# A change to a kernel

A Trainium2 kernel in Tile for eight cores. Each change is traced through the code before it is run; then its result is given, and at the end why.

## The inputs

From the reference program:

~~~python
kernel_name = 'mk_adj_resnorm_d1_adj_r2_cd0312'
_drawn_inputs = setup_float32
def setup_float32(seed: int=0):
    np.random.seed(seed)
    _w = jnp.asarray
    def _rec_inputs():
        import jax
        import jax.numpy as jnp
        _gk = jax.random.key(0)
        x = -0.000929 + 1 * jax.random.normal(jax.random.fold_in(_gk, 1), (2048, 256), jnp.float32)
        _a = jax.random.bernoulli(jax.random.fold_in(_gk, 2), 0.00390625, (2048, 2048))
        _af = _a.astype(jnp.float32)
        _af = _af * jax.random.uniform(jax.random.fold_in(_gk, 3), (2048, 2048), jnp.float32, 0.05, 5.22011)
        adj = _af
        return (x, adj)
    x, adj = _rec_inputs()
    def _L0_gnn_setup():
        import jax, jax.numpy as jnp
        import numpy as np
        N = 1024
        HID = 256
        H = 8
        key = jax.random.key(0)
        ks = jax.random.split(key, 8)
        x = jax.random.normal(ks[0], (N, HID), dtype=jnp.float32)
        sp = jax.random.normal(ks[1], (N, N), dtype=jnp.float32)
        zero_mask = jax.random.uniform(ks[2], (N, N)) < 0.2
        spatial_encoding = jnp.where(zero_mask, 0.0, sp)
        edge_encoding = jax.random.normal(ks[3], (N, N), dtype=jnp.float32)
        s = 1.0 / np.sqrt(HID)
        Wq = jax.random.normal(ks[4], (HID, HID * H), dtype=jnp.float32) * s
        Wk = jax.random.normal(ks[5], (HID, HID * H), dtype=jnp.float32) * s
        Wv = jax.random.normal(ks[6], (HID, HID * H), dtype=jnp.float32) * s
        Wout = jax.random.normal(ks[7], (HID * H, HID), dtype=jnp.float32) * (1.0 / np.sqrt(HID * H))
        return {'x': x, 'spatial_encoding': spatial_encoding, 'edge_encoding': edge_encoding, 'Wq': Wq, 'Wk': Wk, 'Wv': Wv, 'Wout': Wout}
    _L0_gnn_all = _L0_gnn_setup()
    _L0_gnn_in = {k: v for k, v in _L0_gnn_all.items() if k in ('Wq', 'Wk', 'Wv', 'Wout')}
    del _L0_gnn_all
    return {'x': x, 'adj': adj, 'L0_gnn_Wq': _L0_gnn_in['Wq'], 'L0_gnn_Wk': _L0_gnn_in['Wk'], 'L0_gnn_Wv': _L0_gnn_in['Wv'], 'L0_gnn_Wout': _L0_gnn_in['Wout']}
def setup_float32(seed=0):
    import zlib
    import numpy as np
    out = dict(_drawn_inputs(seed))
    spreads = {}
    factors = {}
    for name, (base, spread) in spreads.items():
        noise = np.random.default_rng([zlib.crc32(name.encode()), seed]).standard_normal(out[name].shape)
        drawn = base * np.exp(spread * noise) if base else spread * noise
        out[name] = jnp.asarray(drawn.astype(out[name].dtype))
    for name, factor in factors.items():
        out[name] = (out[name] * factor).astype(out[name].dtype)
    return out
def setup_inputs():
    return {k: jnp.asarray(v).astype(jnp.bfloat16) for k, v in setup_float32(0).items()}
~~~

## The kernel

This version passes the check below.

~~~python
from contextlib import ExitStack
from concourse import mybir
from concourse.masks import make_identity
CORES = ("core_a", "core_b", "hbm")
BF = mybir.dt.bfloat16
F32 = mybir.dt.float32
ALU = mybir.AluOpType
ACTF = mybir.ActivationFunctionType
AX = mybir.AxisListType
PE = mybir.EngineType.PE
DVE = mybir.EngineType.DVE
ACT = mybir.EngineType.Activation
def input_shard_spec():
    return {
        "x": (CORES, None),
        "adj": (CORES, None),
        "L0_gnn_Wout": (CORES, None),
    }
def kernel(tc, ins, outs):
    nc = tc.nc
    x, adj = ins["x"], ins["adj"]
    wq, wk, wv, wout = (ins["L0_gnn_W" + n] for n in ("q", "k", "v", "out"))
    out = outs[0]
    BLOCKS = [(0, 0, 4), (1, 0, 4), (2, 0, 4), (3, 0, 3), (3, 3, 1)]
    NB = 4
    with ExitStack() as st:
        const = st.enter_context(tc.sbuf_pool(name="const", bufs=1))
        work = st.enter_context(tc.sbuf_pool(name="work", bufs=2))
        loop = st.enter_context(tc.sbuf_pool(name="loop", bufs=4))
        ps = st.enter_context(tc.psum_pool(name="ps", bufs=4))
        pacc = st.enter_context(tc.psum_pool(name="pacc", bufs=1))
        st.enter_context(tc.manual_schedule(engines={PE, ACT, DVE}))
        nc.scalar.preload_act_table_set("natural_log_exp_and_others")
        ident = const.tile([128, 128], BF, name="ident")
        make_identity(nc, ident[:])
        xs = const.tile([128, 2, 256], BF, name="xs")
        nc.sync.dma_start(out=xs[:], in_=x.rearrange("(h p) k -> p h k", p=128))
        W = {n: const.tile([128, 2, 2048], BF, name="w" + n) for n in "kqv"}
        wdram = {"k": wk, "q": wq, "v": wv}
        def load_w(n, half):
            cols = slice(half * 1024, half * 1024 + 1024)
            nc.sync.dma_start(out=W[n][:, :, cols], in_=wdram[n].rearrange("(h p) c -> p h c", p=128)[:, :, cols])
        adjt = [const.tile([128, 2048], BF, name=f"adj{t}") for t in range(2)]
        load_w("k", 0)
        nc.sync.dma_start(out=adjt[0][:], in_=adj[0:128, :])
        load_w("k", 1)
        load_w("q", 0)
        load_w("q", 1)
        nc.sync.dma_start(out=adjt[1][:], in_=adj[128:256, :])
        load_w("v", 0)
        load_w("v", 1)
        wo = const.tile([128, 2, 256], BF, name="wo")
        nc.sync.dma_start(out=wo[:], in_=wout.rearrange("(h p) k -> p h k", p=128))
        xl = const.tile([64, NB, 256], BF, name="xl")
        nc.sync.dma_start(out=xl[:], in_=x.rearrange("(b w) k -> w b k", w=64))
        x16 = const.tile([16, 256], BF, name="x16")
        nc.sync.dma_start(out=x16[:], in_=x[240:256, :])
        zw = const.tile([128, 512], BF, name="zw")
        nc.vector.memset(zw[:], 0.0)
        eps = const.tile([128, 1], F32, name="eps")
        nc.vector.memset(eps[:], 1e-5)
        warm = ps.tile([128, 512], F32, name="warm", tag="s")
        for _ in range(8):
            nc.tensor.matmul(warm[:], zw[:, 0:128], zw[:], start=True, stop=True)
        sel = const.tile([128, 4, 64], BF, name="sel")
        nc.gpsimd.memset(sel[:], 0.0)
        s16 = const.tile([128, 16], BF, name="s16")
        with nc.allow_low_precision(reason="exact 0/1"):
            nc.vector.tensor_reduce(
                out=s16[:], in_=ident[:].rearrange("k (R p) -> k p R", p=16), axis=AX.X, op=ALU.add
            )
        for s in range(4):
            nc.gpsimd.tensor_copy(sel[:, s, 16 * s : 16 * s + 16], s16[:])
        xT = const.tile([128, 2, 256], BF, name="xT")
        pt = ps.tile([128, 2, 256], BF, name="pt", tag="s")
        for kc in range(2):
            for h in range(2):
                nc.tensor.transpose(pt[:, kc, h * 128 : h * 128 + 128], xs[:, h, kc * 128 : kc * 128 + 128], ident[:])
        nc.scalar.copy(xT[:], pt[:])
        wsend = const.tile([128, NB, 16, 64], BF, name="wsend")
        every = const.tile([128, NB, 8, 16, 64], BF, name="every")
        psend = W["k"][:].rearrange("p a (b d) -> p (a b) d", d=256)
        precv = const.tile([128, 16, 256], BF, name="precv")
        frecv = const.tile([128, 8, 256], BF, name="frecv")
        ysend = W["q"][0:64, 0, 0:1024].rearrange("p (b d) -> p b d", b=NB)
        yall = const.tile([64, NB, 8, 256], BF, name="yall")
        xres = const.tile([128, 256], BF, name="xres")
        QT = const.tile([128, 2, 16, 8, 16], BF, name="QT")
        KT = const.tile([128, 2, 8, 256], BF, name="KT")
        VT = const.tile([128, 2, 8, 256], BF, name="VT")
        V = const.tile([128, 16, 257], BF, name="V")
        nc.gpsimd.memset(V[:, :, 256:257], 1.0)
        wn, tts, nms = {}, {}, {}
        def gate_dve(t):
            tt = tts[t] = work.tile([128, 2048], BF, name="tt")
            nc.vector.tensor_scalar(tt[:], adjt[t][:], 0.0, -1.0e30, ALU.is_equal, ALU.mult)
            yield
            nc.vector.tensor_tensor(tt[:], tt[:], adjt[t][:], ALU.add)
            yield
            m1 = work.tile([128, 1024], BF, name="m1")
            nc.vector.tensor_tensor(m1[:], tt[:, 0:1024], tt[:, 1024:2048], ALU.max)
            nc.vector.tensor_tensor(m1[:, 0:512], m1[:, 0:512], m1[:, 512:1024], ALU.max)
            yield
            nc.vector.tensor_tensor(m1[:, 0:256], m1[:, 0:256], m1[:, 256:512], ALU.max)
            mx = work.tile([128, 1], F32, name="mx")
            nc.vector.tensor_reduce(out=mx[:], in_=m1[:, 0:256], axis=AX.X, op=ALU.max)
            nm = nms[t] = work.tile([128, 1], F32, name="nm")
            nc.vector.tensor_scalar(nm[:], mx[:], -5.0e5, -2.0, ALU.max, ALU.mult)
            yield
        def gate_exp(t):
            wn[t] = work.tile([128, 8, 256], BF, name="wn")
            nc.scalar.activation(
                out=wn[t][:], in_=tts[t][:].rearrange("n (r j) -> n j r", j=8), func=ACTF.Exp, bias=nms[t][:],
                scale=2.0,
            )
        def gate_transpose(t, g):
            pt = ps.tile([128, 8, 128], BF, name="ptw", tag="s")
            for c in range(8):
                mc = 8 * g + c
                nc.tensor.transpose(pt[:, c, :], wn[t][:, mc // 2, (mc % 2) * 128 : (mc % 2) * 128 + 128], ident[:])
            dst = wsend[:, 2 * t : 2 * t + 2, 8 * g : 8 * g + 8, :].rearrange("p b c w -> p c b w")
            src = pt[:].rearrange("p c (b w) -> p c b w", b=2)
            if g == 0:
                nc.vector.tensor_copy(dst, src)
            else:
                nc.scalar.copy(dst, src)
        def project(n, j, on_act):
            pp = ps.tile([128, 2, 256], F32, name="pp", tag="s")
            for dc in range(2):
                for kc in range(2):
                    nc.tensor.matmul(
                        pp[:, dc, :], W[n][:, kc, j * 256 + dc * 128 : j * 256 + dc * 128 + 128], xT[:, kc, :],
                        start=(kc == 0), stop=(kc == 1),
                    )
            if n == "q":
                dst = QT[:].rearrange("d c B R (l j) -> d c R B l j", j=8)[:, :, :, :, :, j]
                src = pp[:].rearrange("d c (R B l) -> d c R B l", R=8, B=16)
                nc.scalar.copy(dst[:, 0], src[:, 0])
                nc.vector.tensor_copy(dst[:, 1], src[:, 1])
            else:
                dst = (KT if n == "k" else VT)[:, :, j, :]
                if on_act:
                    nc.scalar.copy(dst, pp[:])
                else:
                    nc.vector.tensor_copy(dst, pp[:])
        def project_v2(mp):
            pp = ps.tile([128, 2, 256], F32, name="pv", tag="s")
            for h in range(2):
                for dc in range(2):
                    nc.tensor.matmul(
                        pp[:, h, :], VT[:, dc, mp, h * 128 : h * 128 + 128], wo[:, dc, :],
                        start=(dc == 0), stop=(dc == 1),
                    )
            if mp % 2:
                nc.scalar.copy(V[:, 2 * mp : 2 * mp + 2, 0:256], pp[:])
            else:
                nc.vector.tensor_copy(V[:, 2 * mp : 2 * mp + 2, 0:256], pp[:])
        with tc.collective(
            replica_groups=[list(range(8))], shared_outs=[every[:], precv[:], yall[:], frecv[:], xres[:]], sems=14
        ) as cc:
            sems = list(cc.sems)
            def send(out_ap, in_ap, acquire, **kw):
                sem = sems.pop(0)
                inc = cc.remote_dma_broadcast_einops(out_ap, in_ap, remote_sem=sem, **kw)
                cc.wait_inc(sem, inc, acquire=[acquire])
            def gather_w(b):
                send(
                    every[:, b].rearrange("p R c n -> p R (c n)"), wsend[:, b].rearrange("p c n -> p (c n)"),
                    every[:, b], repeat="R p e -> S p R e",
                )
            def layernorm(y, rows, dst):
                stt = work.tile([128, 6], F32, name="stt")
                nc.vector.bn_stats(stt[0:rows], y)
                mv = work.tile([128, 2], F32, name="mv")
                nc.vector.bn_aggr(mv[0:rows], stt[0:rows])
                yield
                ri = work.tile([128, 1], F32, name="ri")
                nc.scalar.activation(out=ri[0:rows], in_=mv[0:rows, 1:2], func=ACTF.Ln, bias=eps[0:rows], scale=1.0)
                nc.scalar.activation(out=ri[0:rows], in_=ri[0:rows], func=ACTF.Exp, scale=-0.5)
                yield
                nc.vector.tensor_scalar(dst, y, mv[0:rows, 0:1], ri[0:rows], ALU.subtract, ALU.mult)
            for j in range(8):
                project("k", j, True)
            for _ in gate_dve(0):
                pass
            gate_exp(0)
            for j in range(4):
                project("q", j, True)
            gate_transpose(0, 0)
            gate_transpose(0, 1)
            gather_w(0)
            gather_w(1)
            for j in range(4, 8):
                project("q", j, True)
            g1 = gate_dve(1)
            for j in range(8):
                project("v", j, j % 2 == 1)
                if j % 2 == 1:
                    next(g1)
            for mp in range(8):
                project_v2(mp)
                if mp == 2:
                    gate_exp(1)
            items = []
            for bi, (b, s0, ns) in enumerate(BLOCKS):
                per = 512 // (128 * ns) if ns in (1, 2, 4) else 1
                for m0 in range(0, 16, per):
                    items.append((bi, list(range(m0, m0 + per))))
            es, ptiles, accs = {}, {}, {}
            def scores(k):
                bi, mcs = items[k]
                b, s0, ns = BLOCKS[bi]
                n = 128 * ns
                sp = ps.tile([128, len(mcs), n], F32, name="sp", tag="s")
                for i, mc in enumerate(mcs):
                    for dc in range(2):
                        nc.tensor.matmul(
                            sp[:, i, :], KT[:, dc, mc // 2, (mc % 2) * 128 : (mc % 2) * 128 + 128],
                            QT[:, dc, 4 * b + s0 : 4 * b + s0 + ns].rearrange("d B R q -> d (B R q)"),
                            start=(dc == 0), stop=(dc == 1),
                        )
                e = es[k] = loop.tile([128, len(mcs), n], BF, name="e")
                nc.scalar.activation(out=e[:], in_=sp[:], func=ACTF.Exp, scale=1.0 / 16.0)
            def gate(k):
                bi, mcs = items[k]
                b, s0, ns = BLOCKS[bi]
                e = es.pop(k)
                p = ptiles[k] = loop.tile([128, len(mcs), ns, 8, 16], BF, name="p")
                if ns > 1:
                    for i, mc in enumerate(mcs):
                        nc.vector.tensor_tensor(
                            p[:, i], e[:, i].rearrange("m (s R q) -> m s R q", s=ns, R=8),
                            every[:, b, :, mc, 16 * s0 : 16 * (s0 + ns)].rearrange("m R (s q) -> m s R q", s=ns),
                            ALU.mult,
                        )
                else:
                    nc.vector.tensor_tensor(
                        p[:, :, 0], e[:].rearrange("m c (R q) -> m c R q", R=8),
                        every[:, b, :, mcs[0] : mcs[-1] + 1, 16 * s0 : 16 * s0 + 16].rearrange("m R c q -> m c R q"),
                        ALU.mult,
                    )
            def attend(k):
                bi, mcs = items[k]
                b, s0, ns = BLOCKS[bi]
                p = ptiles.pop(k)
                if mcs[0] == 0:
                    for s in range(ns):
                        accs[bi, s] = pacc.tile([128, 257], F32, name=f"acc{s0 + s}")
                for i, mc in enumerate(mcs):
                    for s in range(ns):
                        nc.tensor.matmul(
                            accs[bi, s][:], p[:, i, s].rearrange("m R q -> m (R q)"), V[:, mc, :],
                            start=(mc == 0), stop=(mc == 15),
                        )
            def finish(bi):
                b, s0, ns = BLOCKS[bi]
                B0 = 4 * b + s0
                rr = work.tile([128, 4], F32, name="rr")
                for s in range(ns):
                    nc.vector.tensor_scalar(rr[:, s : s + 1], accs[bi, s][:, 256:257], 1e-30, None, ALU.max)
                    nc.vector.reciprocal(rr[:, s : s + 1], rr[:, s : s + 1])
                    if s % 2 == 1:
                        for s_ in (s, s - 1):
                            dst, src = psend[:, B0 + s_, :], accs[bi, s_][:, 0:256]
                            if s_ % 2:
                                nc.scalar.activation(out=dst, in_=src, func=ACTF.Copy, scale=rr[:, s_ : s_ + 1])
                            else:
                                nc.vector.tensor_scalar(dst, src, rr[:, s_ : s_ + 1], None, ALU.mult)
                if ns % 2:
                    s = ns - 1
                    nc.vector.tensor_scalar(
                        psend[:, B0 + s, :], accs[bi, s][:, 0:256], rr[:, s : s + 1], None, ALU.mult
                    )
                if bi < len(BLOCKS) - 1:
                    send(
                        precv[:, B0 : B0 + ns].rearrange("p s d -> p (s d)"),
                        psend[:, B0 : B0 + ns].rearrange("p s d -> p (s d)"),
                        precv[:, B0 : B0 + ns], rearrange="R (S p) e -> S (R p) e",
                    )
                else:
                    send(frecv[:], psend[:, B0, :], frecv[:], repeat="R p f -> S p R f")
            def reduce_own(bi):
                b, s0, ns = BLOCKS[bi]
                rows = 16 * ns
                rs = ps.tile([64, 256], F32, name="rs", tag="s")
                for s in range(ns):
                    nc.tensor.matmul(
                        rs[:], sel[:, s, :], precv[:, 4 * b + s0 + s, :], start=(s == 0), stop=(s == ns - 1)
                    )
                yield
                y = work.tile([64, 256], F32, name="y")
                nc.vector.tensor_tensor(y[0:rows], rs[0:rows], xl[0:rows, b, :], ALU.add)
                yield from layernorm(y[0:rows], rows, ysend[0:rows, b, :])
                send(
                    yall[0:rows, b], ysend[0:rows, b, :], yall[0:rows, b], repeat="R p f -> S p R f",
                )
                nc.sync.dma_start(
                    out=out.rearrange("(R b w) d -> b w R d", R=8, b=NB)[b, 0:rows], in_=yall[0:rows, b]
                )
                yield
            LA = 3
            last_of, first_of = {}, {}
            for k, (bi, _) in enumerate(items):
                first_of.setdefault(bi, k)
                last_of[bi] = k
            for k in range(LA):
                scores(k)
                gate(k)
            side = None
            for k in range(len(items)):
                bi = items[k][0]
                if k + LA < len(items):
                    scores(k + LA)
                if k == last_of[bi]:
                    attend(k)
                    finish(bi)
                    if k + LA < len(items):
                        gate(k + LA)
                else:
                    if k + LA < len(items):
                        gate(k + LA)
                    attend(k)
                if k in (3, 4):
                    gate_transpose(1, k - 3)
                    if k == 4:
                        gather_w(2)
                        gather_w(3)
                        send(xres[:], x16[:], xres[:], repeat="R q d -> S (R q) d")
                if 1 <= bi < 4 and k - first_of[bi] == 6:
                    side = reduce_own(bi - 1)
                if side is not None:
                    next(side, None)
            for _ in reduce_own(3):
                pass
            fs = ps.tile([128, 256], F32, name="fs", tag="s")
            for r in range(8):
                nc.tensor.matmul(fs[:], ident[:], frecv[:, r, :], start=(r == 0), stop=(r == 7))
            y = work.tile([128, 256], F32, name="yf")
            nc.vector.tensor_tensor(y[:], fs[:], xres[:], ALU.add)
            yo = const.tile([128, 256], BF, name="yo")
            for _ in layernorm(y[:], 128, yo[:]):
                pass
            for R in range(8):
                eng = nc.sync if R % 2 else nc.scalar
                eng.dma_start(out=out[256 * R + 240 : 256 * R + 256, :], in_=yo[16 * R : 16 * R + 16, :])
~~~

## The check

Each version is built for the chip and then run in the instruction-level simulator with its race detector on. The run must end, and the outputs must be finite and agree with the reference within bounds. A version can fail by a data race, a semaphore race, a deadlock, NaN or inf, wrong values, a read of memory that it has not written, or a refusal by the build. The simulator fills memory that was never written with NaN and refuses most reads of bytes that still belong to an earlier tile. Tile gives a tile its slot at its first write; tiles of one tag take their slots in the order in which the code first writes them, while other ready work may be reordered; a deadlock over slots is found when the kernel is built.

## Change 1, to the kernel above

~~~diff
--- before.py
+++ after.py
@@ -26,22 +26,24 @@
     with ExitStack() as st:
         const = st.enter_context(tc.sbuf_pool(name="const", bufs=1))
         work = st.enter_context(tc.sbuf_pool(name="work", bufs=2))
-        loop = st.enter_context(tc.sbuf_pool(name="loop", bufs=4))
         ps = st.enter_context(tc.psum_pool(name="ps", bufs=4))
         pacc = st.enter_context(tc.psum_pool(name="pacc", bufs=1))
+        early_stack = ExitStack()
+        early = early_stack.enter_context(tc.sbuf_pool(name="early", bufs=1))
         st.enter_context(tc.manual_schedule(engines={PE, ACT, DVE}))
         nc.scalar.preload_act_table_set("natural_log_exp_and_others")
         ident = const.tile([128, 128], BF, name="ident")
         make_identity(nc, ident[:])
-        xs = const.tile([128, 2, 256], BF, name="xs")
+        xs = early.tile([128, 2, 256], BF, name="xs")
         nc.sync.dma_start(out=xs[:], in_=x.rearrange("(h p) k -> p h k", p=128))
-        W = {n: const.tile([128, 2, 2048], BF, name="w" + n) for n in "kqv"}
+        W = {n: early.tile([128, 2, 2048], BF, name="w" + n) for n in "kqv"}
         wdram = {"k": wk, "q": wq, "v": wv}
-        def load_w(n, half):
-            cols = slice(half * 1024, half * 1024 + 1024)
+        def load_w(n, half, lo=0, hi=1024):
+            cols = slice(half * 1024 + lo, half * 1024 + hi)
             nc.sync.dma_start(out=W[n][:, :, cols], in_=wdram[n].rearrange("(h p) c -> p h c", p=128)[:, :, cols])
-        adjt = [const.tile([128, 2048], BF, name=f"adj{t}") for t in range(2)]
-        load_w("k", 0)
+        adjt = [early.tile([128, 2048], BF, name=f"adj{t}") for t in range(2)]
+        load_w("k", 0, 0, 512)
+        load_w("k", 0, 512, 1024)
         nc.sync.dma_start(out=adjt[0][:], in_=adj[0:128, :])
         load_w("k", 1)
         load_w("q", 0)
@@ -49,18 +51,18 @@
         nc.sync.dma_start(out=adjt[1][:], in_=adj[128:256, :])
         load_w("v", 0)
         load_w("v", 1)
-        wo = const.tile([128, 2, 256], BF, name="wo")
+        wo = early.tile([128, 2, 256], BF, name="wo")
         nc.sync.dma_start(out=wo[:], in_=wout.rearrange("(h p) k -> p h k", p=128))
         xl = const.tile([64, NB, 256], BF, name="xl")
         nc.sync.dma_start(out=xl[:], in_=x.rearrange("(b w) k -> w b k", w=64))
         x16 = const.tile([16, 256], BF, name="x16")
         nc.sync.dma_start(out=x16[:], in_=x[240:256, :])
-        zw = const.tile([128, 512], BF, name="zw")
+        zw = early.tile([128, 512], BF, name="zw")
         nc.vector.memset(zw[:], 0.0)
         eps = const.tile([128, 1], F32, name="eps")
         nc.vector.memset(eps[:], 1e-5)
         warm = ps.tile([128, 512], F32, name="warm", tag="s")
-        for _ in range(8):
+        for _ in range(7):
             nc.tensor.matmul(warm[:], zw[:, 0:128], zw[:], start=True, stop=True)
         sel = const.tile([128, 4, 64], BF, name="sel")
         nc.gpsimd.memset(sel[:], 0.0)
@@ -76,29 +78,29 @@
         for kc in range(2):
             for h in range(2):
                 nc.tensor.transpose(pt[:, kc, h * 128 : h * 128 + 128], xs[:, h, kc * 128 : kc * 128 + 128], ident[:])
-        nc.scalar.copy(xT[:], pt[:])
+        nc.scalar.copy(xT[:, 0], pt[:, 0])
+        nc.vector.tensor_copy(xT[:, 1], pt[:, 1])
         wsend = const.tile([128, NB, 16, 64], BF, name="wsend")
         every = const.tile([128, NB, 8, 16, 64], BF, name="every")
-        psend = W["k"][:].rearrange("p a (b d) -> p (a b) d", d=256)
-        precv = const.tile([128, 16, 256], BF, name="precv")
+        precv = const.tile([64, 3, 8, 256], BF, name="precv")
+        precv3 = const.tile([128, 3, 256], BF, name="precv3")
         frecv = const.tile([128, 8, 256], BF, name="frecv")
-        ysend = W["q"][0:64, 0, 0:1024].rearrange("p (b d) -> p b d", b=NB)
         yall = const.tile([64, NB, 8, 256], BF, name="yall")
         xres = const.tile([128, 256], BF, name="xres")
         QT = const.tile([128, 2, 16, 8, 16], BF, name="QT")
         KT = const.tile([128, 2, 8, 256], BF, name="KT")
-        VT = const.tile([128, 2, 8, 256], BF, name="VT")
+        VT = early.tile([128, 2, 8, 256], BF, name="VT")
         V = const.tile([128, 16, 257], BF, name="V")
         nc.gpsimd.memset(V[:, :, 256:257], 1.0)
-        wn, tts, nms = {}, {}, {}
+        wn, nms = {}, {}
         def gate_dve(t):
-            tt = tts[t] = work.tile([128, 2048], BF, name="tt")
+            tt = early.tile([128, 2048], BF, name="tt")
             nc.vector.tensor_scalar(tt[:], adjt[t][:], 0.0, -1.0e30, ALU.is_equal, ALU.mult)
             yield
-            nc.vector.tensor_tensor(tt[:], tt[:], adjt[t][:], ALU.add)
+            nc.vector.tensor_tensor(adjt[t][:], tt[:], adjt[t][:], ALU.add)
             yield
-            m1 = work.tile([128, 1024], BF, name="m1")
-            nc.vector.tensor_tensor(m1[:], tt[:, 0:1024], tt[:, 1024:2048], ALU.max)
+            m1 = tt
+            nc.vector.tensor_tensor(m1[:, 0:1024], adjt[t][:, 0:1024], adjt[t][:, 1024:2048], ALU.max)
             nc.vector.tensor_tensor(m1[:, 0:512], m1[:, 0:512], m1[:, 512:1024], ALU.max)
             yield
             nc.vector.tensor_tensor(m1[:, 0:256], m1[:, 0:256], m1[:, 256:512], ALU.max)
@@ -110,7 +112,7 @@
         def gate_exp(t):
             wn[t] = work.tile([128, 8, 256], BF, name="wn")
             nc.scalar.activation(
-                out=wn[t][:], in_=tts[t][:].rearrange("n (r j) -> n j r", j=8), func=ACTF.Exp, bias=nms[t][:],
+                out=wn[t][:], in_=adjt[t][:].rearrange("n (r j) -> n j r", j=8), func=ACTF.Exp, bias=nms[t][:],
                 scale=2.0,
             )
         def gate_transpose(t, g):
@@ -124,8 +126,14 @@
                 nc.vector.tensor_copy(dst, src)
             else:
                 nc.scalar.copy(dst, src)
+        banks = {"n": 0}
+        def bank(shape):
+            banks["n"] += 1
+            if banks["n"] % 2:
+                return ps.tile(shape, F32, name="pp", tag="s")
+            return pacc.tile(shape, F32, name="pa", tag=f"acc{banks['n'] // 2 % 4}")
         def project(n, j, on_act):
-            pp = ps.tile([128, 2, 256], F32, name="pp", tag="s")
+            pp = bank([128, 2, 256])
             for dc in range(2):
                 for kc in range(2):
                     nc.tensor.matmul(
@@ -144,7 +152,7 @@
                 else:
                     nc.vector.tensor_copy(dst, pp[:])
         def project_v2(mp):
-            pp = ps.tile([128, 2, 256], F32, name="pv", tag="s")
+            pp = bank([128, 2, 256])
             for h in range(2):
                 for dc in range(2):
                     nc.tensor.matmul(
@@ -156,7 +164,7 @@
             else:
                 nc.vector.tensor_copy(V[:, 2 * mp : 2 * mp + 2, 0:256], pp[:])
         with tc.collective(
-            replica_groups=[list(range(8))], shared_outs=[every[:], precv[:], yall[:], frecv[:], xres[:]], sems=14
+            replica_groups=[list(range(8))], shared_outs=[every[:], precv[:], precv3[:], yall[:], frecv[:], xres[:]], sems=14
         ) as cc:
             sems = list(cc.sems)
             def send(out_ap, in_ap, acquire, **kw):
@@ -201,6 +209,11 @@
                 project_v2(mp)
                 if mp == 2:
                     gate_exp(1)
+            early_stack.close()
+            loop = st.enter_context(tc.sbuf_pool(name="loop", bufs=6, reuse_waits="tile"))
+            late = st.enter_context(tc.sbuf_pool(name="late", bufs=1, reuse_waits="tile"))
+            psend = late.tile([128, 16, 256], BF, name="psend")
+            ysend = late.tile([64, NB, 256], BF, name="ysend")
             items = []
             for bi, (b, s0, ns) in enumerate(BLOCKS):
                 per = 512 // (128 * ns) if ns in (1, 2, 4) else 1
@@ -258,39 +271,27 @@
                 rr = work.tile([128, 4], F32, name="rr")
                 for s in range(ns):
                     nc.vector.tensor_scalar(rr[:, s : s + 1], accs[bi, s][:, 256:257], 1e-30, None, ALU.max)
-                    nc.vector.reciprocal(rr[:, s : s + 1], rr[:, s : s + 1])
-                    if s % 2 == 1:
-                        for s_ in (s, s - 1):
-                            dst, src = psend[:, B0 + s_, :], accs[bi, s_][:, 0:256]
-                            if s_ % 2:
-                                nc.scalar.activation(out=dst, in_=src, func=ACTF.Copy, scale=rr[:, s_ : s_ + 1])
-                            else:
-                                nc.vector.tensor_scalar(dst, src, rr[:, s_ : s_ + 1], None, ALU.mult)
-                if ns % 2:
-                    s = ns - 1
-                    nc.vector.tensor_scalar(
-                        psend[:, B0 + s, :], accs[bi, s][:, 0:256], rr[:, s : s + 1], None, ALU.mult
-                    )
-                if bi < len(BLOCKS) - 1:
+                nc.vector.reciprocal(rr[:, 0:ns], rr[:, 0:ns])
+                for s in range(ns):
+                    dst, src = psend[:, B0 + s, :], accs[bi, s][:, 0:256]
+                    if s % 2:
+                        nc.scalar.activation(out=dst, in_=src, func=ACTF.Copy, scale=rr[:, s : s + 1])
+                    else:
+                        nc.vector.tensor_scalar(dst, src, rr[:, s : s + 1], None, ALU.mult)
+                if bi < 3:
                     send(
-                        precv[:, B0 : B0 + ns].rearrange("p s d -> p (s d)"),
+                        precv[:, bi], psend[:, B0 : B0 + ns], precv[:, bi], rearrange="R (S p) s d -> S (s p) R d",
+                    )
+                elif bi == 3:
+                    send(
+                        precv3[:].rearrange("p s d -> p (s d)"),
                         psend[:, B0 : B0 + ns].rearrange("p s d -> p (s d)"),
-                        precv[:, B0 : B0 + ns], rearrange="R (S p) e -> S (R p) e",
+                        precv3[:], rearrange="R (S p) e -> S (R p) e",
                     )
                 else:
                     send(frecv[:], psend[:, B0, :], frecv[:], repeat="R p f -> S p R f")
-            def reduce_own(bi):
-                b, s0, ns = BLOCKS[bi]
-                rows = 16 * ns
-                rs = ps.tile([64, 256], F32, name="rs", tag="s")
-                for s in range(ns):
-                    nc.tensor.matmul(
-                        rs[:], sel[:, s, :], precv[:, 4 * b + s0 + s, :], start=(s == 0), stop=(s == ns - 1)
-                    )
-                yield
-                y = work.tile([64, 256], F32, name="y")
-                nc.vector.tensor_tensor(y[0:rows], rs[0:rows], xl[0:rows, b, :], ALU.add)
-                yield from layernorm(y[0:rows], rows, ysend[0:rows, b, :])
+            def store_own(b, rows, y):
+                yield from layernorm(y, rows, ysend[0:rows, b, :])
                 send(
                     yall[0:rows, b], ysend[0:rows, b, :], yall[0:rows, b], repeat="R p f -> S p R f",
                 )
@@ -298,48 +299,64 @@
                     out=out.rearrange("(R b w) d -> b w R d", R=8, b=NB)[b, 0:rows], in_=yall[0:rows, b]
                 )
                 yield
-            LA = 3
+            def reduce_dve(b):
+                y = work.tile([64, 256], F32, name="y")
+                for c in range(4):
+                    cs = slice(64 * c, 64 * c + 64)
+                    nc.vector.tensor_reduce(
+                        out=y[:, cs], in_=precv[:, b, :, cs].rearrange("w R d -> w d R"), axis=AX.X, op=ALU.add
+                    )
+                    yield
+                nc.vector.tensor_tensor(y[:], y[:], xl[:, b, :], ALU.add)
+                yield from store_own(b, 64, y[:])
+            def reduce_pe():
+                rs = ps.tile([64, 256], F32, name="rs", tag="s")
+                nc.tensor.matmul(rs[0:48], ident[0:64, 0:48], xl[:, 3, :], start=True, stop=False)
+                for s in range(3):
+                    nc.tensor.matmul(rs[0:48], sel[:, s, 0:48], precv3[:, s, :], start=False, stop=(s == 2))
+                yield from store_own(3, 48, rs[0:48])
             last_of, first_of = {}, {}
             for k, (bi, _) in enumerate(items):
                 first_of.setdefault(bi, k)
                 last_of[bi] = k
-            for k in range(LA):
-                scores(k)
-                gate(k)
+            ahead = {"s": 0, "g": 0}
+            def scores_to(k):
+                while ahead["s"] < min(k, len(items) - 1) + 1:
+                    scores(ahead["s"])
+                    ahead["s"] += 1
+            def gates_to(k):
+                while ahead["g"] < min(k, len(items) - 1) + 1:
+                    gate(ahead["g"])
+                    ahead["g"] += 1
             side = None
             for k in range(len(items)):
                 bi = items[k][0]
-                if k + LA < len(items):
-                    scores(k + LA)
+                boundary = 0 < bi < 4 and k == first_of[bi]
+                scores_to(k + (4 if boundary else 3))
+                if k != last_of[bi] or bi == 3:
+                    gates_to(k + 3)
+                attend(k)
                 if k == last_of[bi]:
-                    attend(k)
                     finish(bi)
-                    if k + LA < len(items):
-                        gate(k + LA)
-                else:
-                    if k + LA < len(items):
-                        gate(k + LA)
-                    attend(k)
                 if k in (3, 4):
                     gate_transpose(1, k - 3)
                     if k == 4:
                         gather_w(2)
                         gather_w(3)
                         send(xres[:], x16[:], xres[:], repeat="R q d -> S (R q) d")
-                if 1 <= bi < 4 and k - first_of[bi] == 6:
-                    side = reduce_own(bi - 1)
+                if 1 <= bi < 4 and k - first_of[bi] == 5:
+                    side = reduce_dve(bi - 1)
                 if side is not None:
                     next(side, None)
-            for _ in reduce_own(3):
+            for _ in reduce_pe():
                 pass
             fs = ps.tile([128, 256], F32, name="fs", tag="s")
+            nc.tensor.matmul(fs[:], ident[:], xres[:], start=True, stop=False)
             for r in range(8):
-                nc.tensor.matmul(fs[:], ident[:], frecv[:, r, :], start=(r == 0), stop=(r == 7))
-            y = work.tile([128, 256], F32, name="yf")
-            nc.vector.tensor_tensor(y[:], fs[:], xres[:], ALU.add)
-            yo = const.tile([128, 256], BF, name="yo")
-            for _ in layernorm(y[:], 128, yo[:]):
+                nc.tensor.matmul(fs[:], ident[:], frecv[:, r, :], start=False, stop=(r == 7))
+            yo = late.tile([128, 256], BF, name="yo")
+            for _ in layernorm(fs[:], 128, yo[:]):
                 pass
-            for R in range(8):
-                eng = nc.sync if R % 2 else nc.scalar
-                eng.dma_start(out=out[256 * R + 240 : 256 * R + 256, :], in_=yo[16 * R : 16 * R + 16, :])
+            nc.sync.dma_start(
+                out=out.rearrange("(R B q) d -> B R q d", R=8, B=16)[15], in_=yo[:].rearrange("(R q) d -> R q d", R=8)
+            )
~~~

### Trace

1. Hunks in order.
 - Pools: `loop` moves later; new `early` pool (bufs=1) takes xs, W, adjt, wo, zw, VT and tt.
 - `load_w` gains lo/hi; the first Wk half is loaded in two pieces; seven warm matmuls.
 - xT evacuation is split over ACT and DVE, both reading bank `pt`.
 - psend and ysend leave W's bytes; precv becomes [64,3,8,256]; precv3 is new.
 - The gate is computed in place in adjt, with `m1 = tt`.
 - `bank` alternates ps tag "s" with pacc tags acc0..acc3.
 - `early_stack.close()`, then loop (bufs=6) and late, which holds psend, ysend and yo.
 - finish: one reciprocal and a new rearrange; reduce_dve, reduce_pe and store_own replace reduce_own.
 - The main loop uses scores_to and gates_to; fs starts with xres; eight output DMAs become one.

2. Are all Wk columns loaded? `slice(half * 1024 + lo, half * 1024 + hi)` gives 0:512, 512:1024, then 1024:2048. Every column has a writer before project reads it.

3. Can the split copy of `pt` collide? ACT reads pt[:,0] and DVE pt[:,1], 512 bytes each in one bank. The PSUM page of the Trainium skill says that even two reads by different engines collide there. Both are accesses to one tile, and Tile serializes a same-bank pair of engines within a tensor. The suspicion closes.

4. Gate in place. tt = (adj==0)*-1e30; adjt = tt+adjt, with output and input addresses equal; tt[0:1024] = max of the adjt halves. tt is no longer needed when it becomes m1. gate_exp reads adjt[t] after the add. For t=1 the tt slot frees after the t=0 tensor_reduce, which is earlier on DVE. g1 has four yields and `next(g1)` runs at j=1,3,5,7; the nm write precedes the fourth yield, so nms[1] exists at mp=2.

5. Banks. There are 32 calls: odd n takes "s", even n takes acc1, acc2, acc3, acc0 in rotation. Each pa tile is [128,2,256] F32, 2048 bytes, one bank. The accumulators use `name=f"acc{s0 + s}"`; the passing code already reuses these names across blocks with bufs=1, and 4+4 banks is exactly PSUM. Each pa is copied out right after its matmuls, so attend(0) waits on copies already queued ahead. No cycle appears.

6. Space. const: every 65536, yall 16384, precv 12288, wsend, QT and KT 8192 each, V 8224, frecv 4096, xl 2048, precv3 1536 and smaller tiles, near 138 KB. work is near 11 KB. early: 24576+8192+8192+4096+1024*3 = 48128. The total is about 197 KB, below 208 KiB by more than 5 KiB. loop 6*2048 plus late 10752 is smaller than early.

7. Does anything still read early memory after close? xs, W, VT and wo are last read in project_v2 and before; adjt[1] by gate_exp(1) at mp=2; gate_transpose(1) reads wn in work. All these readers are emitted before the close, and `reuse_waits="tile"` orders the new first writes behind old tiles. No remote destination lies in early, since the shared_outs are all const tiles.

8. Slots in the loop. Blocks 0-3 have 16 items each, block 4 has 4 (per=4), total 68. k=0: scores 0..3, gates 0..3, attend 0. k=14: gates through 17. k=15: scores through 18, no gate, attend 15, finish(0). k=16: scores through 20; e18, e19 and e20 await gates, three of six slots. gates_to(19) leaves p16..p19, four of six. Score 20's PSUM slot frees with exp 16, long queued. attend(16) needs acc0..3, whose readers in finish(0) precede on DVE and ACT. k=63: gates through 66 run before attend(63); block 4 uses acc3, free since block 2. k=67: min caps at 67. No wait points forward.

9. Semaphores. Sends: gather_w 4, xres 1, finish 5, store_own 4, total 14, equal to `sems=14`. Each send pops its own, so none is shared.

10. The new block exchange. `"R (S p) s d -> S (s p) R d"`: source [128,4,256], S=8, p=16; destination partitions s*16+p = 64, free dims R=8 and d=256, matching precv[:, bi]. Row w=16s+p is node 16*(4b+s)+p, the row of xl[w,b]. The sum over R equals the former sel matmul. Is the address form legal? s is a free dimension at the source and part of the partition at the destination, and the DMA page warns that a non-leading dim stepping partitions mis-addresses, with an exemption for shape registers. The expansion inside `remote_dma_broadcast_einops` is not printed and it returns its own inc; this stays a residual risk.

11. reduce_dve. Four reductions of [64,64,8] write F32 columns 0:64 to 192:256 of y, so y is complete before the add. It starts five items into the next block and needs about seven trips, so it ends before the following block. Wide sums into F32 give no low-precision complaint.

12. reduce_pe. `ident[0:64, 0:48]` with xl[:,3] opens rs[0:48] with start=True; three sel matmuls add rows 16s..16s+15 from precv3. Bits are cleared and set over quadrants 0 and 1 together, so accumulation holds. bn_stats and tensor_scalar read F32 PSUM as the only tensor input, which is legal. rs is read by store_own within its slot life.

13. fs. ident times xres starts, then eight frecv matmuls accumulate; the sum equals the former add. xres is acquired through wait_inc on its send, made at k=4.

14. finish. `reciprocal(rr[:, 0:ns])` follows all ns max writes. psend rows B0+s are distinct for every block, so no DMA source is overwritten.

15. Final DMA. Source `yo[:].rearrange("(R q) d -> R q d", R=8)` is partition step 16 count 8, then step 1 count 16. Destination row is 256R+240+q, the right mapping. The same warning applies: dim 1 steps a partition. Unlike the warned `(k p) f -> p k f` form, R and q are contiguous and together walk partitions 0..127 in order, equal to [128,256]. Whether it is folded is not printed; the flat reading gives the right bytes.

16. Weighing. Slots, banks, semaphores and mapping all close. The riskiest accesses are the partition-splitting patterns in steps 10 and 15; the matching shapes `precv[:, bi]` and `[15]` support the right bytes. The forecast is a pass, with residual risk of refusal or wrong addresses there.

Verdict before the run: it passes the check (chance of passing: 70 in 100).

### Result

The version read memory that it had not written, or went out of bounds.

~~~text
concourse.bass_interp.WorkerFailure: Worker process crashed during simulation: 1 (exit code 1), 2 (exit code 1), 3 (exit code 1), 4 (exit code 1), 5 (exit code 1), 6 (exit code 1), 7 (exit code 1)
Worker 1 raised ValueError: yo_1366: access pattern [[4096, 8], [1, 4096]] at element offset 0, with 2-byte elements, spans bytes [0, 8192) of each partition, counted from the tensor's first byte there, but the tensor's bytes there are [0, 512). On trn2 a run past the end does not wrap into the next partition: it lands on whatever is allocated after the tensor in the same one. Keep the access inside the tensor, or allocate one tensor that covers the whole range
(The other workers' errors are in this exception's `raised`, and on stderr.)
~~~

## Trying a fix

Step 15 names it. In the source `yo[:].rearrange("(R q) d -> R q d", R=8)`, [4096, 8] steps 16 partitions of 256 elements, and [1, 4096] folds q and d: 8192 bytes against `yo`'s 512. Each DMA must walk its partitions in dim 0; eight 16-row slices supply that.

~~~diff
--- before.py
+++ after.py
@@ -358,5 +358,5 @@
             for _ in layernorm(fs[:], 128, yo[:]):
                 pass
-            nc.sync.dma_start(
-                out=out.rearrange("(R B q) d -> B R q d", R=8, B=16)[15], in_=yo[:].rearrange("(R q) d -> R q d", R=8)
-            )
+            for R in range(8):
+                eng = nc.sync if R % 2 else nc.scalar
+                eng.dma_start(out=out[256 * R + 240 : 256 * R + 256, :], in_=yo[16 * R : 16 * R + 16, :])
~~~

Each source becomes a [16, 256] slice whose dim 0 walks partitions and whose 512-byte row stays inside `yo`. The destination rows 256R+240 to 256R+255 remain the same, and the passing kernel used these eight DMAs. No tile, bank or semaphore of the collective is added. The main risk is a fault hidden behind this one: a race or wrong values from the new block exchange of step 10, whose expansion is not printed. A pass is likely. Chance of passing: 85 in 100.

The patched version passed the check.

The pass confirms that the addressing fault is cured; the patched version was not run on a chip. Eight stores over SP and ACT bring back the old output code, so the change's merge into one DMA is given up, and the rest of the change stays. The block exchange of step 10 passed with everything else and was not tested alone, so its pattern is not proven separately.

## Why change 1 failed

The deciding rule is on the Trainium skill's DMA page: the partition comes from dim 0 only, and later steps run on inside that partition. Before the change each store took a slice of 16 partitions, whose dim 0 walked them one by one.

A chip would give wrong output too: by that page such an access builds, runs and takes the bytes beyond the row from whatever lies after the tile in the same partition. Only partitions 0, 16, 32 and so on would be read, and each would supply only its row q=0 correctly, so 15 of every 16 output rows of this store would be wrong.

The trace in hindsight. Step 15 went wrong. It found the very form, "dim 1 steps a partition", then set the warning aside because R and q "together walk partitions 0..127 in order", and concluded "the flat reading gives the right bytes". The flat reading is exactly what the SBUF and DMA pages deny. The distinction drawn from `(k p) f -> p k f` has no support: the rule covers a source whose non-leading dim steps whole partitions, and contiguity does not exempt it.

Step 16 then listed this access as a residual risk beside step 10 and still forecast a pass. Its claims that the "mapping" closes and that the matching shape `[15]` supports the right bytes were false for this store: equal shapes say nothing about which partition each step reaches. Step 10's pattern sits in the collective call, whose expansion is not printed; the patched version keeps it and passed.

Step 6 says "smaller tiles" without listing them; its margin was large enough for that not to matter.

To carry over. When a DMA takes a rearranged SBUF operand, write out its [step, count] pairs: the dims after the first must stay inside one partition's row. A later dim that steps a whole row, or a folded run longer than the row such as [1, 4096] here, leaves that row even if the rows are consecutive partitions. The DMA page exempts only a destination walked through a DGE shape register.
